# A change to a kernel

A Trainium2 kernel in Tile for eight cores. Each change is traced through the code before it is run; then its result is given, and at the end why.

## The inputs

From the reference program:

~~~python
kernel_name = 'mk_perceiver_d1_seqx_r4_7af662'
~~~

The reference program's inputs, by name, type and shape, before any split over the cores:

~~~text
x: bfloat16 [64, 32, 256]
ctx_1024: bfloat16 [64, 257, 256]
L0_xattn_Wq: bfloat16 [256, 256]
L0_xattn_bq: bfloat16 [256]
L0_xattn_Wk: bfloat16 [256, 256]
L0_xattn_bk: bfloat16 [256]
L0_xattn_Wv: bfloat16 [256, 256]
L0_xattn_bv: bfloat16 [256]
L0_xattn_Wo: bfloat16 [256, 256]
L0_xattn_bo: bfloat16 [256]
L0_attn_ln1_w: bfloat16 [256]
L0_attn_ln2_w: bfloat16 [256]
L0_attn_time_decay: bfloat16 [256]
L0_attn_time_first: bfloat16 [256]
L0_attn_time_mix_k: bfloat16 [256]
L0_attn_time_mix_v: bfloat16 [256]
L0_attn_time_mix_r: bfloat16 [256]
L0_attn_W_key: bfloat16 [256, 256]
L0_attn_W_value: bfloat16 [256, 256]
L0_attn_W_recept: bfloat16 [256, 256]
L0_attn_W_out: bfloat16 [256, 256]
L0_attn_time_mix_k2: bfloat16 [256]
L0_attn_time_mix_r2: bfloat16 [256]
L0_attn_W_key2: bfloat16 [256, 1024]
L0_attn_W_value2: bfloat16 [1024, 256]
L0_attn_W_recept2: bfloat16 [256, 256]
L0_ffn_w_gate: bfloat16 [8, 256]
L0_ffn_W1: bfloat16 [8, 256, 1024]
L0_ffn_b1: bfloat16 [8, 1024]
L0_ffn_W2: bfloat16 [8, 1024, 256]
L0_ffn_b2: bfloat16 [8, 256]
~~~

## The kernel

This version passes the check below. Parts that the changes do not touch are left out, as marked.

~~~python
import contextlib
from concourse import bass, mybir
from concourse.masks import make_identity
from concourse.kernels.custom_comms.mesh import tile_mesh_allgather_device
F32 = mybir.dt.float32
BF = mybir.dt.bfloat16
I32 = mybir.dt.int32
U32 = mybir.dt.uint32
ALU = mybir.AluOpType
ACT = mybir.ActivationFunctionType
AX = mybir.AxisListType
CORES = ("core_a", "core_b", "hbm")
NB, T, C = 8, 32, 256
NK = 257
NE, HID = 8, 1024
E20 = 485165195.40979
EM20 = 2.061153622438558e-09
A_ = "L0_attn_"
def input_shard_spec():
    return {"x": (CORES, None, None), "ctx_1024": (CORES, None, None)}
def kernel(tc, ins, outs):
    nc = tc.nc
    V, S, G, PE, SY = nc.vector, nc.scalar, nc.gpsimd, nc.tensor, nc.sync
    x_in = ins["x"][:, :, :].flatten_outer_dims()
    ctx_in = ins["ctx_1024"][:, :, :].flatten_outer_dims()
    out = outs[0][:, :, :].flatten_outer_dims()
    with contextlib.ExitStack() as es:
        cst = es.enter_context(tc.sbuf_pool(name="cst", bufs=1))
        wk = es.enter_context(tc.sbuf_pool(name="wk", bufs=2))
        ps = es.enter_context(tc.psum_pool(name="ps", bufs=1))
        def ptile(shape, tag, dt=F32):
            return ps.tile(shape, dt, tag=tag, bufs={"pj": 2, "S": 4, "pv": 1, "tr": 1}[tag], name=tag)
        def pj(shape, dt=F32):
            return ptile(shape, "pj", dt)
        def ct(shape, dt, name, **kw):
            return cst.tile(shape, dt, name=name, **kw)
        def wt(shape, dt, name, bufs=2, tag=None):
            return wk.tile(shape, dt, tag=tag or name, bufs=bufs, name=name)
        x_sb = ct([128, 2, C], BF, "x_sb")
        SY.dma_start(out=x_sb[:], in_=x_in.rearrange("(n p) c -> p n c", p=128))
        cT = ct([128, 2, NB * NK + 8], BF, "cT", tag="cT")
        ctail = ct([128, 2, 16], BF, "ctail")
        for r0, r1 in ((0, 272), (272, 528), (528, 1040), (1040, 2048)):
            SY.dma_start_transpose(out=cT[:, :, r0:r1], in_=ctx_in[r0:r1, :])
        last_sy = [SY.dma_start_transpose(out=ctail[:], in_=ctx_in[2040:2056, :])]
        def wload(eng, name, tag):
            t = wt([128, 2, C], BF, name + "_ld", 2, tag)
            eng.dma_start(out=t[:], in_=ins[name][:, :].rearrange("(o p) c -> p o c", p=128))
            return t
        Wk_ld = wload(S, "L0_xattn_Wk", "den")
        S.preload_act_table_set("natural_log_exp_and_others")
        Wq_ld = wload(S, "L0_xattn_Wq", "num")
        Wv_ld = wload(S, "L0_xattn_Wv", "ev")
        bqrow = ct([2, 128], BF, "bqrow")
        G.dma_start(out=bqrow[:], in_=ins["L0_xattn_bq"][:].rearrange("(c p) -> c p", p=128))
        ident = ct([128, 128], BF, "ident")
        make_identity(nc, ident[:])
        identf = ct([128, 128], F32, "identf")
        G.tensor_copy(identf[:], ident[:])
        mask4 = ct([128, 2, 4], F32, "mask4")
        V.memset(mask4[:], 0.25)
        G.affine_select(out=mask4[:], in_=mask4[:], compare_op=ALU.is_ge, fill=0.0, base=0,
                        pattern=[[-64, 2], [-16, 4]], channel_multiplier=1)
        G.affine_select(out=mask4[:], in_=mask4[:], compare_op=ALU.is_ge, fill=0.0, base=15,
                        pattern=[[64, 2], [16, 4]], channel_multiplier=-1)
        m4 = ct([128, 4], F32, "m4")
        V.tensor_tensor(m4[:], mask4[:, 0, :], mask4[:, 1, :], ALU.add)
        rowm = ct([128, 2], F32, "rowm")
        V.memset(rowm[:], 0.0)
        V.memset(rowm[0:64, 0:1], 1.0)
        V.memset(rowm[64:128, 1:2], 1.0)
        eps = ct([128, 3], F32, "eps")
        V.memset(eps[:, 0:1], 1e-5)
        V.memset(eps[:, 1:2], 1e-11 / (1.0 + 1e-6))
        V.memset(eps[:, 2:3], 1e-6)
        Vb = [ct([128, 2, 16, 17], BF, f"Vb{b}") for b in range(NB)]
        for t in Vb:
            G.memset(t[:, :, :, 16:17], 1.0)
        hacc = ct([128, 2, 2], F32, "hacc")
        V.memset(hacc[:], 0.0)
        for r in range(4):
            G.affine_select(out=hacc[:], in_=hacc[:], compare_op=ALU.not_equal, fill=1.0, base=-32 * r,
                            pattern=[[-1, 2], [-2, 2]], channel_multiplier=1)
        hsel = ct([128, 2, 2, 4], F32, "hsel")
        V.tensor_copy(hsel[:], hacc[:].unsqueeze(3).to_broadcast([128, 2, 2, 4]))
        plz = [ct([128, 4, 32], BF, f"plz{n}") for n in range(2)]
        for t in plz:
            V.memset(t[:], 0.0)
        vnA = [A_ + n for n in ("ln1_w", "time_mix_k", "time_mix_v", "time_mix_r", "time_mix_k2", "time_mix_r2", "ln2_w")]
        vnB = ["L0_xattn_bv", "L0_xattn_bo", A_ + "time_decay", A_ + "time_first"]
        vrA = ct([2 * len(vnA), 128], BF, "vrA")
        vrB = ct([2 * len(vnB), 128], BF, "vrB")
        for i, n in enumerate(vnA):
            G.dma_start(out=vrA[2 * i:2 * i + 2, :], in_=ins[n][:].rearrange("(c p) -> c p", p=128))
        wr = {}
        small = ct([128, 4, 2, C], BF, "smallraw", tag="W1_6")
        def rload(n, t=None, **kw):
            k, m = ins[n].shape
            if t is None:
                t = ct([128, k // 128, m], BF, n + "_sb", **kw)
            with tc.issue_after(last_sy[0].ins):
                last_sy[0] = SY.dma_start(out=t[:], in_=ins[n][:, :].rearrange("(c p) m -> p c m", p=128))
            wr[n] = t
        for k, n in enumerate(("W_key", "W_value", "W_recept")):
            rload(A_ + n, small[:, k, :, :])
        for i, n in enumerate(vnB):
            with tc.issue_after(last_sy[0].ins):
                last_sy[0] = SY.dma_start(out=vrB[2 * i:2 * i + 2, :], in_=ins[n][:].rearrange("(c p) -> c p", p=128))
        Wo_ld = wload(G, "L0_xattn_Wo", "vs")
        rload(A_ + "W_key2", tag="W1last")
        rload(A_ + "W_recept2", small[:, 3, :, :])
        for n in ("W_out", "W_value2"):
            rload(A_ + n)
        b1pad = ct([128, HID], BF, "b1pad")
        b2pad = ct([128, C], BF, "b2pad")
        gaterow = ct([NE, C], BF, "gaterow")
        W1s, W2s = [None] * NE, [None] * NE
        halves = [(e, w) for e in range(6) for w in range(2)] + [(6, 1), (7, 1), (6, 0), (7, 0)]
        def load_half(i):
            e, w = halves[i]
            with tc.issue_after(last_sy[0].ins):
                if w == 0:
                    t = ct([128, 2, HID], BF, f"W1_{e}", tag="W1last" if e == NE - 1 else f"W1_{e}")
                    last_sy[0] = SY.dma_start(out=t[:], in_=ins["L0_ffn_W1"][e, :, :].rearrange("(c p) m -> p c m", p=128))
                    W1s[e] = t
                else:
                    t = ct([128, 8, C], BF, f"W2_{e}")
                    last_sy[0] = SY.dma_start(out=t[:], in_=ins["L0_ffn_W2"][e, :, :].rearrange("(c p) m -> p c m", p=128))
                    W2s[e] = t
        def wT(ld, eng, name, tag):
            t = ct([128, 2, 256], BF, name + "_T")
            tp = ptile([128, 2, 256], tag, BF)
            for c in range(2):
                for o in range(2):
                    PE.transpose(tp[:, c, o * 128:(o + 1) * 128], ld[:, o, c * 128:(c + 1) * 128], ident[:])
            eng(t[:], tp[:])
            return t
        tp = ptile([128, 2], "tr", BF)
        PE.transpose(tp[:], bqrow[:], ident[0:2, 0:2])
        bqT = ct([128, 2], F32, "bqT")
        V.tensor_copy(bqT[:], tp[:])
        cen = ct([128, 2, C], BF, "cen")
        G.memset(cen[:], -1.0 / C)
        for c in range(2):
            G.tensor_tensor(cen[:, c, c * 128:(c + 1) * 128], ident[:], cen[:, c, c * 128:(c + 1) * 128], ALU.add)
        P_ = {"cen": cen}
        xmv = [ct([128, 2], F32, f"xmv{n}") for n in range(2)]
        xst = [ct([128, 6], F32, f"xst{n}") for n in range(2)]
        xrs = [ct([128, 1], F32, f"xrs{n}") for n in range(2)]
        xn = [ct([128, C], BF, f"xn{n}") for n in range(2)]
        WkT = wT(Wk_ld, S.copy, "Wk", "tr")
        WqT = wT(Wq_ld, S.copy, "Wq", "S")
        Qm = [ct([128, 2, 4, 4, T], BF, f"Qm{n}") for n in range(2)]
        def query(n):
            V.bn_stats(xst[n][:], x_sb[:, n, :])
            V.bn_aggr(xmv[n][:], xst[n][:])
            S.activation(xrs[n][:], xmv[n][:, 1:2], ACT.Ln, bias=eps[:, 0:1])
            S.activation(xrs[n][:], xrs[n][:], ACT.Exp, scale=-0.5)
            V.tensor_scalar(xn[n][:], x_sb[:, n, :], xmv[n][:, 0:1], xrs[n][:], ALU.subtract, ALU.mult)
            tp = ptile([128, 2, 128], "pv", BF)
            for c in range(2):
                PE.transpose(tp[:, c, :], xn[n][:, c * 128:(c + 1) * 128], ident[:])
            xnT = wt([128, 2, 128], BF, "xnT", 2, "O")
            V.tensor_copy(xnT[:], tp[:])
            qps = ptile([128, 2, 128], "S")
# ... lines 166 to 168 left out
            QT = wt([128, 2, 128], BF, "QT", 2, "OT")
            for h in range(2):
                V.tensor_scalar(QT[:, h, :], qps[:, h, :], bqT[:, h:h + 1], None, ALU.add)
            for j in range(4):
                V.tensor_scalar(Qm[n][:, :, :, j, :], QT[:].rearrange("p h (b t) -> p h b t", t=T), m4[:, j:j + 1], None, ALU.mult)
        query(0)
        WvT = wT(Wv_ld, V.tensor_copy, "Wv", "S")
        SLn = [ct([128, 4, 4], F32, f"SLn{n}") for n in range(2)]
        VL = [ct([128, 16, 17], BF, f"VL{n}") for n in range(2)]
        def last_keys(bs):
            nb, n, k0 = len(bs), bs[0] // 4, bs[0] % 4
            clast = cT[:, :, bs[0] * NK + NK - 1:bs[-1] * NK + NK:NK]
            klp = ptile([128, 2, nb], "pv")
            for h in range(2):
                for c in range(2):
                    PE.matmul(klp[:, h, :], WkT[:, c, h * 128:(h + 1) * 128], clast[:, c, :], start=c == 0, stop=c == 1)
            KLm = wt([128, 2, nb, 2], BF, f"KLm{nb}")
            for g in range(2):
                V.tensor_scalar(KLm[:, :, :, g], klp[:], rowm[:, g:g + 1], None, ALU.mult)
            slp = ptile([128, nb, 2, 2], "tr")
            for k in range(nb):
                for h in range(2):
                    PE.matmul(slp[:, k, :, h], Qm[n][:, h, k0 + k, :, :].rearrange("p j t -> p (j t)"), KLm[:, h, k, :],
                              start=True, stop=True)
            V.tensor_scalar(SLn[n][:, k0:k0 + nb, :], slp[:].rearrange("p b g h -> p b (g h)"), -1.0, None, ALU.mult)
        clxs = [ct([128, 2, 4, 32], BF, f"clx{n}") for n in range(2)]
        def last_cols(n):
            clast = cT[:, :, 4 * n * NK + NK - 1:(4 * n + 3) * NK + NK:NK]
            G.tensor_copy(clxs[n][:], clast.unsqueeze(3).to_broadcast([128, 2, 4, 32]))
            G.tensor_copy(VL[n][:, :, 16], hsel[:].rearrange("p a g j -> p (a g j)"))
        def last_values(n):
            clx = clxs[n]
            vlp = ptile([128, C], "pv")
            for c in range(2):
                PE.matmul(vlp[:], clx[:, c, :, :].rearrange("p b r -> p (b r)"), WvT[:, c, :], start=c == 0, stop=c == 1)
            hv = hsel[:].rearrange("p a g j -> p (a g j)")
            V.tensor_tensor(VL[n][:, :, 0:16], vlp[:].rearrange("p (h d) -> p h d", d=16),
                            hv.unsqueeze(2).to_broadcast([128, 16, 16]), ALU.mult)
        nmall = [ct([128, 4, 4], F32, f"nmall{n}") for n in range(2)]
        def attn_batch(b):
            n, b4 = b // 4, b % 4
            KT = wt([128, 2, 256], BF, "KT")
            kp = pj([128, 2, 256])
            for h in range(2):
                for c in range(2):
                    PE.matmul(kp[:, h, :], WkT[:, c, h * 128:(h + 1) * 128],
                              cT[:, c, NK * b:NK * b + 256], start=c == 0, stop=c == 1)
            S.copy(KT[:], kp[:])
            sp = [ptile([128, 2, 256], "S") for g in range(2)]
            for h in range(2):
                for g in range(2):
                    PE.matmul(sp[g][:, h, :], Qm[n][64 * g:64 * g + 64, h, b4, :, :].rearrange("p j t -> p (j t)"),
                              KT[64 * g:64 * g + 64, h, :], start=True, stop=True)
            P = wt([128, 4, 256], BF, "P", 3)
            for g in range(2):
                mx = wt([128, 2], F32, "mx", 4)
                V.tensor_reduce(mx[:], sp[g][:], AX.X, ALU.max, negate=True)
                V.tensor_tensor(nmall[n][:, b4, 2 * g:2 * g + 2], mx[:], SLn[n][:, b4, 2 * g:2 * g + 2], ALU.min)
                for h in range(2):
                    i = 2 * g + h
                    S.activation(P[:, i, :], sp[g][:, h, :], ACT.Exp, bias=nmall[n][:, b4, i:i + 1])
            PT = wt([128, 8, 128], BF, "PT", 8)
            with tc.issue_after(last_sy[0].ins):
                last_sy[0] = SY.dma_start_transpose(out=PT[:], in_=P[:].rearrange("p a k -> p (a k)"))
            vp = pj([128, 2, 256])
            for k in range(2):
                for c in range(2):
                    PE.matmul(vp[:, k, :], cT[:, c, NK * b + k * 128:NK * b + k * 128 + 128], WvT[:, c, :],
                              start=c == 0, stop=c == 1)
            V.tensor_copy(Vb[b][:, :, :, 0:16], vp[:].rearrange("p k (h d) -> p k h d", d=16))
            return PT
        def attn_out(n, pts, tag):
            pl = wt([128, 4, 4], F32, "pl")
            V.tensor_tensor(pl[:], nmall[n][:], SLn[n][:], ALU.subtract)
            S.activation(plz[n][:, :, 0:4], pl[:], ACT.Exp)
            tp = ptile([128, 128], "tr", BF)
            PE.transpose(tp[:], plz[n][:].rearrange("p b r -> p (b r)"), ident[:])
            plT = wt([128, 128], BF, "plT")
            V.tensor_copy(plT[:], tp[:])
            pv = ptile([128, 16, 17], tag)
            for b4 in range(4):
                for h in range(16):
                    hh, g, j = h // 8, (h // 4) % 2, h % 4
                    i = 2 * g + hh
                    for k in range(2):
                        PE.matmul(pv[32 * b4:32 * b4 + 32, h, :], pts[b4][:, 2 * i + k, j * 32:j * 32 + 32],
                                  Vb[n * 4 + b4][:, k, h, :], start=h + k == 0, stop=False)
            for j in range(4):
                for b4 in range(4):
                    r = slice(32 * b4, 32 * b4 + 32)
                    PE.matmul(pv[r, j:16:4, :], plT[r, j * 32:j * 32 + 32], VL[n][r, j:16:4, :], start=False, stop=j == 3)
            rec = wt([128, 16], F32, "rec")
            V.reciprocal(rec[:], pv[:, :, 16])
            O = wt([128, C], BF, "O")
            V.tensor_tensor(O[:].rearrange("p (h d) -> p h d", d=16), pv[:, :, 0:16],
                            rec[:].unsqueeze(2).to_broadcast([128, 16, 16]), ALU.mult)
            return O
        RS1 = (1.0 + 1e-6) ** -0.5
        hTs, Xs, h2Ts = [], [], []
        for n in range(2):
            hTs.append(ct([128, 2, 4, 33], BF, f"hT{n}"))
            h2Ts.append(ct([128, 2, 4, 33], BF, f"h2T{n}"))
            Xs.append(ct([128, 2, 2, 4, 33], F32, f"X{n}"))
        def prep_small():
            mean = ct([128, 128], BF, "mean")
            G.memset(mean[:], 1.0 / C)
            P_["mean"] = mean
            for t in hTs + h2Ts:
                G.memset(t[:, :, :, 0:1], 0.0)
            for t in Xs:
                G.memset(t[:, :, :, :, 0:1].rearrange("p a c b o -> p (a c b) o"), 0.0)
        def prep_vec():
            vA = ct([128, len(vnA), 2], F32, "vA")
            tp = ptile([128, 2 * len(vnA)], "S", BF)
            PE.transpose(tp[:], vrA[:], ident[0:2 * len(vnA), 0:2 * len(vnA)])
            V.tensor_copy(vA[:].rearrange("p a b -> p (a b)"), tp[:])
            fac = ct([128, 5, 2, 2], F32, "fac")
            onem = ct([128, 5, 2], F32, "onem")
            V.tensor_scalar(onem[:], vA[:, 1:6, :], -1.0, 1.0, ALU.mult, ALU.add)
            for lo, hi, ln, sc in ((0, 3, 0, RS1), (3, 5, 6, 1.0)):
                lnb = vA[:, ln:ln + 1, :].to_broadcast([128, hi - lo, 2])
                V.scalar_tensor_tensor(fac[:, lo:hi, 0, :], vA[:, 1 + lo:1 + hi, :], sc, lnb, ALU.mult, ALU.mult)
                V.scalar_tensor_tensor(fac[:, lo:hi, 1, :], onem[:, lo:hi, :], sc, lnb, ALU.mult, ALU.mult)
            P_["fac"] = fac
        def mixw(wname, i):
            w, fac = wr[A_ + wname], P_["fac"]
            m = w.shape[2]
            r = ct([128, 2, 2, m], BF, wname + "_mx")
            for c in range(2):
                for s in range(2):
                    G.tensor_tensor(r[:, c, s, :], w[:, c, :], fac[:, i, s, c:c + 1].to_broadcast([128, m]), ALU.mult)
            P_[wname] = r
        def prep_vec2():
            vB = ct([128, len(vnB), 2], F32, "vB")
            tp = ptile([128, 2 * len(vnB)], "S", BF)
            PE.transpose(tp[:], vrB[:], ident[0:2 * len(vnB), 0:2 * len(vnB)])
            V.tensor_copy(vB[:].rearrange("p a b -> p (a b)"), tp[:])
            P_["u"] = vB[:, 3, :]
            bvb = ct([128, 2, 2, 128], BF, "bvb")
            for k in range(2):
                for c in range(2):
                    G.tensor_copy(bvb[:, k, c, :], vB[:, k, c:c + 1].to_broadcast([128, 128]))
            P_["bvb"] = bvb
            ewt = ct([128, 2], F32, "ewt")
            S.activation(ewt[:], vB[:, 2, :], ACT.Exp)
            V.tensor_scalar(ewt[:], ewt[:], -1.0, -20.0, ALU.mult, ALU.max)
            ew = ct([128, 2], F32, "ew")
            S.activation(ew[:], ewt[:], ACT.Exp)
# ... lines 317 to 320 left out
            for c in range(2):
                V.tensor_scalar(D0[:, :, c, :, 1:33],
                                ones32[:].unsqueeze(1).unsqueeze(1).to_broadcast([128, 2, 4, 32]),
                                ew[:, c:c + 1], None, ALU.mult)
            P_["D0"] = D0
        def prep_wo():
            cen = P_["cen"]
            WocT = ct([128, 2, C], BF, "WocT")
            tp = ptile([128, 2, C], "S")
            for c in range(2):
                for o in range(2):
                    PE.matmul(tp[:, c, :], Wo_ld[:, o, c * 128:(c + 1) * 128], cen[:, o, :], start=o == 0, stop=o == 1)
            S.copy(WocT[:], tp[:])
            xresc = [ct([128, C], F32, f"xresc{n}") for n in range(2)]
            for n in range(2):
                V.tensor_scalar(xresc[n][:], x_sb[:, n, :], xmv[n][:, 0:1], None, ALU.subtract)
            P_.update(WocT=WocT, xresc=xresc)
        def prep_wo2():
            P_["WoT"] = wT(Wo_ld, V.tensor_copy, "Wo", "S")
        cwpad = ct([128, 2, 128], BF, "cwpad")
# ... lines 341 to 344 left out
        yts = [ct([128, 2, 2, 128], BF, f"yt{k}") for k in range(2)]
        def prep_b():
            iot32 = ct([128, 128], I32, "iot32")
            G.iota(iot32[:], pattern=[[1, 128]], base=1, channel_multiplier=0)
# ... lines 349 to 369 left out
            tp = ptile([128, 2, 8], "tr", BF)
# ... lines 371 to 375 left out
        OTs, Us = [None, None], [None, None]
        def rstd(var, e, name):
            r = wt([128, 128], F32, name, 4, "rs")
            S.activation(r[:], var, ACT.Ln, bias=eps[:, e:e + 1])
            S.activation(r[:], r[:], ACT.Exp, scale=-0.5)
            return r
        def bc2(r):
            return r[:].unsqueeze(1).to_broadcast([128, 2, 128])
        def chain(n, O):
            a = (lambda sh, dt=F32: ptile(sh, "pv", dt)) if n == 0 else (lambda sh, dt=F32: ptile(sh, "pj", dt))
            b = (lambda sh, dt=F32: ptile(sh, "tr", dt)) if n == 0 else (lambda sh, dt=F32: ptile(sh, "S", dt))
            mean, u_ = P_["mean"], P_["u"]
            hT, h2T, X = hTs[n], h2Ts[n], Xs[n]
            r4 = lambda t: t.rearrange("p c (b t) -> p c b t", t=32)
            def meansq(src, name):
                sq = wt([128, 2, 128], BF, "sq")
                S.activation(sq[:], src, ACT.Square)
                var = b([128, 128])
                for c in range(2):
                    PE.matmul(var[:], mean[:], sq[:, c, :], start=c == 0, stop=c == 1)
                return var
            OT = wt([128, 2, 128], BF, "OT")
# ... lines 398 to 421 left out
            G.tensor_tensor(xnl[:], x1s[:], bc2(rx), ALU.mult)
            def mixmm(dst, W, m, h):
                k = 0
                for c in range(2):
                    for s in range(2):
                        PE.matmul(dst, W[:, c, s, m * 128:(m + 1) * 128], h[:, c, :, 1 - s:33 - s], start=k == 0, stop=k == 3)
                        k += 1
# ... lines 429 to 437 left out
            E = wt([128, 2, 2, 128], F32, "E")
# ... lines 439 to 498 left out
            for o in range(2):
                for ht in range(8):
                    PE.matmul(v2[:, o, :], wr[A_ + "W_value2"][:, ht, o * 128:(o + 1) * 128], k2[:, ht, :], start=ht == 0, stop=ht == 7)
            ch = wt([128, 2, 128], F32, "ch", 2, "ev")
            V.tensor_tensor(ch[:], v2[:], z[:], ALU.mult)
            x3 = wt([128, 2, 128], BF, "x3")
            V.tensor_tensor(x3[:], ch[:], xx[:], ALU.add)
            U = wt([128, 2, 128], F32, "U")
            G.tensor_tensor(U[:], ch[:], x2s[:], ALU.add)
            Us[n] = U
            xc = a([128, 2, 128])
# ... lines 510 to 515 left out
            V.tensor_tensor(xbT[:], xc[:], bc2(rs3), ALU.mult)
            lp = a([128, NE])
            for c in range(2):
                PE.matmul(lp[:], xbT[:, c, :], P_["gT"][:, c, :], start=c == 0, stop=c == 1)
            tp = b([128, 2, 128], BF)
            for c in range(2):
                PE.transpose(tp[:, c, :], xbT[:, c, :], ident[:])
            S.copy(xbt[:, n, :], tp[:].rearrange("p c t -> p (c t)"))
            lg = wt([128, NE], F32, "lg")
            V.tensor_copy(lg[:], lp[:])
            top = wt([128, 8], F32, "top")
            V.max(top[:], lg[:])
            ix = wt([128, 8], U32, "ix")
            V.max_index(ix[:], top[:], lg[:])
            ixf = wt([128, 2], F32, "ixf")
            V.tensor_copy(ixf[:], ix[:, 0:2])
            sel = wt([128, NE], F32, "sel")
            V.tensor_scalar(sel[:], P_["iot8"][:], ixf[:, 0:1], None, ALU.is_equal)
            V.scalar_tensor_tensor(Ab[:, n, :], P_["iot8"][:], ixf[:, 1:2], sel[:], ALU.is_equal, ALU.add)
            rp = b([128, NE])
            PE.matmul(rp[:], P_["tri"][:], Ab[:, n, :], start=True, stop=True)
            V.scalar_tensor_tensor(rk[:, n, :], rp[:], 1.0, Ab[:, n, :], ALU.add, ALU.mult)
            nt = wt([128, 1], F32, "nt")
            G.tensor_scalar(nt[:], top[:, 0:1], -1.0, None, ALU.mult)
            ex = wt([128, NE], F32, "ex")
            esum = wt([128, 1], F32, "esum")
            S.activation(ex[:], lg[:], ACT.Exp, bias=nt[:], accum_out=esum[:])
            V.reciprocal(esum[:], esum[:])
            V.scalar_tensor_tensor(cwall[:, n, :], ex[:], esum[:], Ab[:, n, :], ALU.mult, ALU.mult)
            cwb = wt([128, NE], BF, "cwb")
            G.tensor_copy(cwb[:], cwall[:, n, :])
            tp = a([NE, 128], BF)
            PE.transpose(tp[:], cwb[:], ident[:])
            V.tensor_copy(cwpad[0:NE, n, :], tp[:])
        pts = []
        prep_small()
        last_keys([0, 1, 2, 3])
        last_cols(0)
        G.tensor_copy(cT[:, :, 2048:2056], ctail[:, :, 8:16])
        last_cols(1)
        for b in range(NB):
            pts.append(attn_batch(b))
            load_half(b)
            if b == 0:
# ... lines 560 to 571 left out
                mixw("W_recept2", 4)
            if b == 3:
                last_values(1)
            if b == 4:
                prep_wo2()
            if b == 5:
                O0 = attn_out(0, pts[0:4], "pv")
            if b == 7:
                O1 = attn_out(1, pts[4:8], "S")
        for i in range(NB, 2 * NE):
            load_half(i)
        prep_b()
        chain(0, O0)
        chain(1, O1)
        cp = ptile([1, 2, NE], "tr")
        PE.matmul(cp[:].rearrange("o n e -> o (n e)"), P_["onec"][:], Ab[:].rearrange("p n e -> p (n e)"), start=True, stop=True)
        cf = ct([1, NE], F32, "cf")
        V.tensor_copy(cf[:], cp[:, 0, :])
        V.tensor_tensor(cf[:], cp[:, 1, :], cf[:], ALU.max)
        ci = ct([1, NE], I32, "ci")
        V.tensor_scalar(ci[:], cf[:], 1.0, None, ALU.max)
        for eng, num in ((PE, 2), (S, 4), (V, 4)):
            regs = [eng.alloc_register(f"cnt{num}_{e}") for e in range(NE)]
            eng.load(regs, ci[0:1, 0:NE])
            for e in range(0, NE, 2):
                eng.move_shape([eng.shape_register(e), eng.shape_register(e + 1)],
                               [[(1, regs[e]), (128, num)], [(1, regs[e + 1]), (128, num)]])
        def dyn(eng, ap, e):
            return ap.shape_from_register(eng.shape_register(e))
        comb = ptile([128, 2, C], "pv")
        for n in range(2):
            for c in range(2):
                PE.matmul(comb[:, n, :], OTs[n][:, c, :], P_["WoT"][:, c, :], start=n + c == 0, stop=False)
            for c in range(2):
                PE.matmul(comb[:, n, :], P_["bvb"][:, 0, c, :], P_["WoT"][:, c, :], start=False, stop=False)
                PE.matmul(comb[:, n, c * 128:(c + 1) * 128], P_["bvb"][:, 1, c, :], ident[:], start=False, stop=False)
            for c in range(2):
                PE.matmul(comb[:, n, c * 128:(c + 1) * 128], Us[n][:, c, :], identf[:], start=False, stop=False)
            PE.matmul(comb[:, n, :], cwpad[:, n, :], b2pad[:], start=False, stop=False)
        ob = ct([128, 2, C], BF, "ob")
        iotb = P_["iotb"]
        for e in range(NE):
            Pd = wt([128, 2, 128], BF, "Pd", 3)
            Pw = wt([128, 2, 128], BF, "Pw", 3)
            for n in range(2):
                V.tensor_scalar(Pd[:, n, :], iotb[:], rk[:, n, e:e + 1], None, ALU.is_equal)
            for n in range(2):
                V.tensor_scalar(Pw[:, n, :], iotb[:], rk[:, n, e:e + 1], cwall[:, n, e:e + 1], ALU.is_equal, ALU.mult)
            xp = pj([128, 2, 2, 128])
            for c in range(2):
                for n in range(2):
                    PE.matmul(xp[:, c, n, :], xbt[:, n, c * 128:(c + 1) * 128], Pd[:, n, :], start=True, stop=True)
            xs = wt([128, 2, 2, 128], BF, "xs", 2, "KT")
            V.tensor_copy(dyn(V, xs[:], e), dyn(V, xp[:], e))
            h1 = []
            for u in range(4):
                hp = ptile([128, 2, 2, 128], "S")
                for q in range(2):
                    ht = u * 2 + q
                    PE.matmul(dyn(PE, hp[:, q, :, :], e), b1pad[:, ht * 128:(ht + 1) * 128], dyn(PE, P_["esel"][:, e, :, :], e),
                              start=True, stop=False)
                    for c in range(2):
                        PE.matmul(dyn(PE, hp[:, q, :, :], e), W1s[e][:, c, ht * 128:(ht + 1) * 128], dyn(PE, xs[:, c, :, :], e),
                                  start=False, stop=c == 1)
                if u % 2 == 0:
                    h1.append(wt([128, 4, 2, 128], BF, "h1", 8, "PT"))
                S.activation(dyn(S, h1[u // 2][:, u % 2 * 2:u % 2 * 2 + 2, :, :], e), dyn(S, hp[:], e), ACT.Gelu)
            yp = pj([128, 2, 2, 128])
            for d in range(2):
                for ht in range(8):
                    PE.matmul(dyn(PE, yp[:, d, :, :], e), W2s[e][:, ht, d * 128:(d + 1) * 128], dyn(PE, h1[ht // 4][:, ht % 4, :, :], e),
                              start=ht == 0, stop=ht == 7)
            yt = yts[e % 2]
            V.tensor_copy(dyn(V, yt[:], e), dyn(V, yp[:], e))
            tp = ptile([128, 2, 384], "tr", BF)
            for n in range(2):
                PE.transpose(tp[:, n, 0:128], Pw[:, n, :], ident[:])
                for d in range(2):
                    PE.transpose(tp[:, n, 128 + d * 128:256 + d * 128], yt[:, d, n, :], ident[:])
            pyt = wt([128, 2, 512], BF, "pyt", 3, "P")
            V.tensor_copy(pyt[:, :, 0:384], tp[:])
            for n in range(2):
                PE.matmul(comb[:, n, :], pyt[:, n, 0:128], pyt[:, n, 128:384], start=False, stop=e == NE - 1 and n == 1)
        V.tensor_tensor(ob[:], comb[:], x_sb[:], ALU.add)
        every = ct([128, 8, 2 * C], BF, "every", tag="cT")
        tile_mesh_allgather_device(tc, every[:], ob[:].rearrange("p n c -> p (n c)"), "R p f -> S p R f",
                                   replica_groups=[list(range(8))])
        SY.dma_start(out=out.rearrange("(r n p) c -> p r n c", r=8, p=128),
                     in_=every[:].rearrange("p r (n c) -> p r n c", n=2))
~~~

## The check

Each version is built for the chip and then run in the instruction-level simulator with its race detector on. The run must end, and the outputs must be finite and agree with the reference within bounds. A version can fail by a data race, a semaphore race, a deadlock, NaN or inf, wrong values, a read of memory that it has not written, or a refusal by the build. The simulator fills memory that was never written with NaN and refuses most reads of bytes that still belong to an earlier tile. Tile gives a tile its slot at its first write; tiles of one tag take their slots in the order in which the code first writes them, while other ready work may be reordered; a deadlock over slots is found when the kernel is built.

## Change 1, to the kernel above

~~~diff
--- before.py
+++ after.py
@@ -16,11 +16,199 @@
 E20 = 485165195.40979
 EM20 = 2.061153622438558e-09
 A_ = "L0_attn_"
+class VT:
+    def __init__(self, rec, shape, alloc, psum, prev):
+        self.rec, self.shape, self.alloc, self.psum, self.prev = rec, list(shape), alloc, psum, prev
+        self.real, self.acc = None, []
+    def __getitem__(self, idx):
+        return VAP(self, idx, [])
+    def get(self):
+        if self.real is None:
+            self.real = self.alloc()
+        return self.real
+class VAP:
+    def __init__(self, vt, idx, chain, tok=None, scale=1.0):
+        self.vt, self.idx, self.chain, self.tok, self.scale = vt, idx, chain, tok, scale
+    def region(self):
+        idx = self.idx if isinstance(self.idx, tuple) else (self.idx,)
+        out = []
+        for d, n in enumerate(self.vt.shape):
+            i = idx[d] if d < len(idx) else slice(None)
+            if isinstance(i, slice):
+                lo, hi, st = i.indices(n)
+                out.append((lo, hi, st))
+            else:
+                out.append((i, i + 1, 1))
+        return out
+    @property
+    def shape(self):
+        idx = self.idx if isinstance(self.idx, tuple) else (self.idx,)
+        ints = [d for d, i in enumerate(idx) if not isinstance(i, slice)]
+        return [-(-(hi - lo) // st) for d, (lo, hi, st) in enumerate(self.region()) if d not in ints]
+    def size(self):
+        n = 1
+        for lo, hi, st in self.region()[1:]:
+            n *= max(1, -(-(hi - lo) // st))
+        return n * self.scale
+    def _add(self, name, a, k):
+        return VAP(self.vt, self.idx, self.chain + [(name, a, k)], self.tok, self.scale)
+    def __getitem__(self, idx):
+        return self._add("__getitem__", (idx,), {})
+    def rearrange(self, *a, **k):
+        return self._add("rearrange", a, k)
+    def unsqueeze(self, *a, **k):
+        return self._add("unsqueeze", a, k)
+    def to_broadcast(self, *a, **k):
+        return self._add("to_broadcast", a, k)
+    def dyn(self, reg, tok):
+        r = self._add("shape_from_register", (reg,), {})
+        r.tok, r.scale = tok, 40 / 128
+        return r
+    def get(self):
+        ap = self.vt.get()[self.idx]
+        for name, a, k in self.chain:
+            ap = getattr(ap, name)(*a, **k)
+        return ap
+class Op:
+    __slots__ = ("i", "eng", "fn", "dur", "lat", "deps", "succ", "prio", "npred", "est", "dma", "start")
+class Recorder:
+    def __init__(self, tc, engines):
+        self.tc, self.ops, self.engines, self.lastdma = tc, [], engines, None
+    def proxy(self, name):
+        return Proxy(self, name)
+    def add(self, eng, fn, reads, writes, dur, lat, dma=0, after=()):
+        o = Op()
+        o.i, o.eng, o.fn, o.dur, o.lat, o.dma = len(self.ops), eng, fn, dur, lat, dma
+        o.deps, o.succ = {}, []
+        for a in after:
+            o.deps[a.i] = 0
+        for ap, wr in [(a, False) for a in reads] + [(a, True) for a in writes]:
+            vt, reg = ap.vt, ap.region()
+            if vt.prev is not None:
+                for p, _, _ in vt.prev.acc:
+                    o.deps[p.i] = 1
+            for p, pr, pw in vt.acc:
+                if p is o:
+                    continue
+                if vt.psum:
+                    if wr or pw or p.eng != eng:
+                        o.deps[p.i] = 1
+                elif (wr or pw) and all(a0 < b1 and b0 < a1 for (a0, a1, _), (b0, b1, _) in zip(reg, pr)):
+                    o.deps[p.i] = 1
+            vt.acc.append((o, reg, wr))
+            if ap.tok is not None:
+                o.deps[ap.tok.i] = 1
+        self.ops.append(o)
+        return o
+    def lag(self, p, o):
+        if p.eng == o.eng and not p.dma:
+            return 0
+        return p.lat
+    def schedule(self):
+        ops = self.ops
+        for o in ops:
+            o.npred, o.est = len(o.deps), 0.0
+            for d in o.deps:
+                ops[d].succ.append(o)
+        for o in reversed(ops):
+            o.prio = o.dur + o.dma + max((self.lag(o, s) + s.prio for s in o.succ), default=0)
+        ready = {e: [] for e in self.engines}
+        free = {e: 0.0 for e in self.engines}
+        for o in ops:
+            if o.npred == 0:
+                ready[o.eng].append(o)
+        dmafree, order = 0.0, []
+        while len(order) < len(ops):
+            best = None
+            for e, l in ready.items():
+                if l:
+                    t = max(free[e], min(o.est for o in l))
+                    if best is None or t < best[0]:
+                        best = (t, e)
+            t, e = best
+            o = max((o for o in ready[e] if o.est <= t), key=lambda o: (o.prio, -o.i))
+            ready[e].remove(o)
+            o.start = t
+            end = free[e] = t + o.dur
+            if o.dma:
+                dmafree = max(dmafree, end + 700) + o.dma
+                end = dmafree
+            order.append(o)
+            for s in o.succ:
+                lag = self.lag(o, s) if s.deps[o.i] else 0
+                s.est = max(s.est, (end if s.deps[o.i] else free[e]) + lag)
+                s.npred -= 1
+                if s.npred == 0:
+                    ready[s.eng].append(s)
+        return order
+    def emit(self):
+        last = {}
+        for o in self.schedule():
+            if o.eng in last:
+                with self.tc.issue_after(last[o.eng].ins):
+                    r = o.fn()
+            else:
+                r = o.fn()
+            if r is not None:
+                last[o.eng] = r
+        return last
+def res(a):
+    if isinstance(a, VAP):
+        return a.get()
+    if isinstance(a, (list, tuple)):
+        return type(a)(res(x) for x in a)
+    return a
+SBUF_FP32 = 1.0417
+class Proxy:
+    def __init__(self, rec, name):
+        self.rec, self.name, self.eng = rec, name, rec.engines[name]
+    def __getattr__(self, m):
+        def call(*a, **k):
+            aps = [x for x in a if isinstance(x, VAP)]
+            writes = [k["out"]] if "out" in k and isinstance(k["out"], VAP) else aps[:1] if "out" not in k else []
+            if "accum_out" in k:
+                writes.append(k["accum_out"])
+            reads = [x for x in aps if not any(x is w for w in writes)]
+            reads += [v for kk, v in k.items() if isinstance(v, VAP) and kk not in ("out", "accum_out")]
+            after, dma = (), 0
+            e = self.name
+            n = max([x.size() for x in writes] + ([x.size() for x in reads[:1]] if m != "matmul" else []) + [1])
+            f32 = any(x.vt.psum or x.vt.f32 for x in reads + writes)
+            if m.startswith("dma_start"):
+                dur = {"sy": 60, "s": 60, "g": 600}[e]
+                dma = 900 * n / 1024 if m.endswith("transpose") else 100 + 1570 * n / 2048
+                lat = 950
+                if e == "sy":
+                    after = (self.rec.lastdma,) if self.rec.lastdma else ()
+            elif e == "pe":
+                four = m == "matmul" and reads[0].vt.f32
+                dur, lat = max(27, n / 1.25 * (4 if four else 1)), 200
+            elif e == "s":
+                dur, lat = 50 + 0.836 * n + (0 if any(x.vt.psum for x in reads) else 43) + (93 if isinstance(k.get("bias"), VAP) else 0), 160
+            elif e == "v":
+                dur, lat = 66 + n * SBUF_FP32 * (1 if f32 or m in ("tensor_reduce", "bn_stats") else 0.25 if "scalar" in m else 0.5), 150
+                if "scan" in m:
+                    dur = 66 + 2 * n * SBUF_FP32
+                if m == "memset":
+                    dur = 60 + n / 4
+            else:
+                per = {"memset": 0.88, "tensor_copy": 0.88, "tensor_tensor": 2.1, "tensor_scalar": 3.6, "affine_select": 0.9}.get(m, 1.0)
+                dur, lat = 100 + per * n, 160
+            rec, eng = self.rec, self.eng
+            def fn():
+                return getattr(eng, m)(*[res(x) for x in a], **{kk: res(v) for kk, v in k.items()})
+            o = rec.add(e, fn, reads, writes, dur, lat, dma, after)
+            if e == "sy" and dma:
+                rec.lastdma = o
+            return o
+        return call
 def input_shard_spec():
     return {"x": (CORES, None, None), "ctx_1024": (CORES, None, None)}
 def kernel(tc, ins, outs):
     nc = tc.nc
-    V, S, G, PE, SY = nc.vector, nc.scalar, nc.gpsimd, nc.tensor, nc.sync
+    engines = {"v": nc.vector, "s": nc.scalar, "g": nc.gpsimd, "pe": nc.tensor, "sy": nc.sync}
+    rec = Recorder(tc, engines)
+    V, S, G, PE, SY = [rec.proxy(e) for e in ("v", "s", "g", "pe", "sy")]
     x_in = ins["x"][:, :, :].flatten_outer_dims()
     ctx_in = ins["ctx_1024"][:, :, :].flatten_outer_dims()
     out = outs[0][:, :, :].flatten_outer_dims()
@@ -28,33 +216,45 @@
         cst = es.enter_context(tc.sbuf_pool(name="cst", bufs=1))
         wk = es.enter_context(tc.sbuf_pool(name="wk", bufs=2))
         ps = es.enter_context(tc.psum_pool(name="ps", bufs=1))
+        slots = {}
+        def vtile(pool, shape, dt, tag, bufs, psum):
+            hist = slots.setdefault(tag, [])
+            k = len(hist)
+            prev = hist[k - bufs] if k >= bufs else None
+            t = VT(rec, shape, lambda: pool.tile(shape, dt, tag=f"{tag}.{k % bufs}", bufs=1, name=f"{tag}_{k % bufs}"), psum, prev)
+            t.f32 = dt == F32
+            hist.append(t)
+            return t
         def ptile(shape, tag, dt=F32):
-            return ps.tile(shape, dt, tag=tag, bufs={"pj": 2, "S": 4, "pv": 1, "tr": 1}[tag], name=tag)
+            return vtile(ps, shape, dt, "ps_" + tag, {"pj": 2, "S": 4, "pv": 1, "tr": 1}[tag], True)
         def pj(shape, dt=F32):
             return ptile(shape, "pj", dt)
-        def ct(shape, dt, name, **kw):
-            return cst.tile(shape, dt, name=name, **kw)
+        def ct(shape, dt, name, tag=None):
+            return vtile(cst, shape, dt, "c_" + (tag or name), 1, False)
         def wt(shape, dt, name, bufs=2, tag=None):
-            return wk.tile(shape, dt, tag=tag or name, bufs=bufs, name=name)
+            tag = tag or name
+            wbufs.setdefault(tag, bufs)
+            return vtile(wk, shape, dt, "w_" + tag, wbufs[tag], False)
+        wbufs = {}
         x_sb = ct([128, 2, C], BF, "x_sb")
         SY.dma_start(out=x_sb[:], in_=x_in.rearrange("(n p) c -> p n c", p=128))
         cT = ct([128, 2, NB * NK + 8], BF, "cT", tag="cT")
         ctail = ct([128, 2, 16], BF, "ctail")
         for r0, r1 in ((0, 272), (272, 528), (528, 1040), (1040, 2048)):
             SY.dma_start_transpose(out=cT[:, :, r0:r1], in_=ctx_in[r0:r1, :])
-        last_sy = [SY.dma_start_transpose(out=ctail[:], in_=ctx_in[2040:2056, :])]
+        SY.dma_start_transpose(out=ctail[:], in_=ctx_in[2040:2056, :])
         def wload(eng, name, tag):
             t = wt([128, 2, C], BF, name + "_ld", 2, tag)
             eng.dma_start(out=t[:], in_=ins[name][:, :].rearrange("(o p) c -> p o c", p=128))
             return t
         Wk_ld = wload(S, "L0_xattn_Wk", "den")
-        S.preload_act_table_set("natural_log_exp_and_others")
+        nc.scalar.preload_act_table_set("natural_log_exp_and_others")
         Wq_ld = wload(S, "L0_xattn_Wq", "num")
         Wv_ld = wload(S, "L0_xattn_Wv", "ev")
         bqrow = ct([2, 128], BF, "bqrow")
         G.dma_start(out=bqrow[:], in_=ins["L0_xattn_bq"][:].rearrange("(c p) -> c p", p=128))
         ident = ct([128, 128], BF, "ident")
-        make_identity(nc, ident[:])
+        rec.add("g", lambda: make_identity(nc, ident[:].get()), [], [ident[:]], 620, 160)
         identf = ct([128, 128], F32, "identf")
         G.tensor_copy(identf[:], ident[:])
         mask4 = ct([128, 2, 4], F32, "mask4")
@@ -98,14 +298,12 @@
             k, m = ins[n].shape
             if t is None:
                 t = ct([128, k // 128, m], BF, n + "_sb", **kw)
-            with tc.issue_after(last_sy[0].ins):
-                last_sy[0] = SY.dma_start(out=t[:], in_=ins[n][:, :].rearrange("(c p) m -> p c m", p=128))
+            SY.dma_start(out=t[:], in_=ins[n][:, :].rearrange("(c p) m -> p c m", p=128))
             wr[n] = t
         for k, n in enumerate(("W_key", "W_value", "W_recept")):
             rload(A_ + n, small[:, k, :, :])
         for i, n in enumerate(vnB):
-            with tc.issue_after(last_sy[0].ins):
-                last_sy[0] = SY.dma_start(out=vrB[2 * i:2 * i + 2, :], in_=ins[n][:].rearrange("(c p) -> c p", p=128))
+            SY.dma_start(out=vrB[2 * i:2 * i + 2, :], in_=ins[n][:].rearrange("(c p) -> c p", p=128))
         Wo_ld = wload(G, "L0_xattn_Wo", "vs")
         rload(A_ + "W_key2", tag="W1last")
         rload(A_ + "W_recept2", small[:, 3, :, :])
@@ -118,15 +316,14 @@
         halves = [(e, w) for e in range(6) for w in range(2)] + [(6, 1), (7, 1), (6, 0), (7, 0)]
         def load_half(i):
             e, w = halves[i]
-            with tc.issue_after(last_sy[0].ins):
-                if w == 0:
-                    t = ct([128, 2, HID], BF, f"W1_{e}", tag="W1last" if e == NE - 1 else f"W1_{e}")
-                    last_sy[0] = SY.dma_start(out=t[:], in_=ins["L0_ffn_W1"][e, :, :].rearrange("(c p) m -> p c m", p=128))
-                    W1s[e] = t
-                else:
-                    t = ct([128, 8, C], BF, f"W2_{e}")
-                    last_sy[0] = SY.dma_start(out=t[:], in_=ins["L0_ffn_W2"][e, :, :].rearrange("(c p) m -> p c m", p=128))
-                    W2s[e] = t
+            if w == 0:
+                t = ct([128, 2, HID], BF, f"W1_{e}", tag="W1last" if e == NE - 1 else f"W1_{e}")
+                SY.dma_start(out=t[:], in_=ins["L0_ffn_W1"][e, :, :].rearrange("(c p) m -> p c m", p=128))
+                W1s[e] = t
+            else:
+                t = ct([128, 8, C], BF, f"W2_{e}")
+                SY.dma_start(out=t[:], in_=ins["L0_ffn_W2"][e, :, :].rearrange("(c p) m -> p c m", p=128))
+                W2s[e] = t
         def wT(ld, eng, name, tag):
             t = ct([128, 2, 256], BF, name + "_T")
             tp = ptile([128, 2, 256], tag, BF)
@@ -228,8 +425,7 @@
                     i = 2 * g + h
                     S.activation(P[:, i, :], sp[g][:, h, :], ACT.Exp, bias=nmall[n][:, b4, i:i + 1])
             PT = wt([128, 8, 128], BF, "PT", 8)
-            with tc.issue_after(last_sy[0].ins):
-                last_sy[0] = SY.dma_start_transpose(out=PT[:], in_=P[:].rearrange("p a k -> p (a k)"))
+            SY.dma_start_transpose(out=PT[:], in_=P[:].rearrange("p a k -> p (a k)"))
             vp = pj([128, 2, 256])
             for k in range(2):
                 for c in range(2):
@@ -590,14 +786,21 @@
         V.tensor_tensor(cf[:], cp[:, 1, :], cf[:], ALU.max)
         ci = ct([1, NE], I32, "ci")
         V.tensor_scalar(ci[:], cf[:], 1.0, None, ALU.max)
-        for eng, num in ((PE, 2), (S, 4), (V, 4)):
-            regs = [eng.alloc_register(f"cnt{num}_{e}") for e in range(NE)]
-            eng.load(regs, ci[0:1, 0:NE])
-            for e in range(0, NE, 2):
-                eng.move_shape([eng.shape_register(e), eng.shape_register(e + 1)],
-                               [[(1, regs[e]), (128, num)], [(1, regs[e + 1]), (128, num)]])
-        def dyn(eng, ap, e):
-            return ap.shape_from_register(eng.shape_register(e))
+        toks = {}
+        def shapes(e, num):
+            eng = engines[e]
+            def fn():
+                regs = [eng.alloc_register(f"cnt{num}{e}_{x}") for x in range(NE)]
+                eng.load(regs, ci[0:1, 0:NE].get())
+                for x in range(0, NE, 2):
+                    r = eng.move_shape([eng.shape_register(x), eng.shape_register(x + 1)],
+                                       [[(1, regs[x]), (128, num)], [(1, regs[x + 1]), (128, num)]])
+                return r
+            toks[e] = rec.add(e, fn, [ci[:]], [], 1500, 0)
+        for e, num in (("pe", 2), ("s", 4), ("v", 4)):
+            shapes(e, num)
+        def dyn(p, ap, e):
+            return ap.dyn(p.eng.shape_register(e), toks[p.name])
         comb = ptile([128, 2, C], "pv")
         for n in range(2):
             for c in range(2):
@@ -654,7 +857,8 @@
                 PE.matmul(comb[:, n, :], pyt[:, n, 0:128], pyt[:, n, 128:384], start=False, stop=e == NE - 1 and n == 1)
         V.tensor_tensor(ob[:], comb[:], x_sb[:], ALU.add)
         every = ct([128, 8, 2 * C], BF, "every", tag="cT")
-        tile_mesh_allgather_device(tc, every[:], ob[:].rearrange("p n c -> p (n c)"), "R p f -> S p R f",
+        rec.emit()
+        tile_mesh_allgather_device(tc, every[:].get(), ob[:].get().rearrange("p n c -> p (n c)"), "R p f -> S p R f",
                                    replica_groups=[list(range(8))])
-        SY.dma_start(out=out.rearrange("(r n p) c -> p r n c", r=8, p=128),
-                     in_=every[:].rearrange("p r (n c) -> p r n c", n=2))
+        nc.sync.dma_start(out=out.rearrange("(r n p) c -> p r n c", r=8, p=128),
+                          in_=every[:].get().rearrange("p r (n c) -> p r n c", n=2))
~~~

### Trace

1. Hunks in diff order.
 - New classes `VT`, `VAP`, `Op`, `Recorder`, `Proxy`: they record calls, schedule them, and issue the real builder calls later.
 - `V, S, G, PE, SY` become proxies.
 - `vtile` splits each tag into `tag.{k % bufs}` with `bufs=1`, for SBUF tags and the PSUM tags pj, S, pv, tr.
 - `last_sy` and its `issue_after` blocks go, at weight loads, vector loads, `load_half` and the PT transpose.
 - `make_identity` becomes a recorded closure; the table preload is issued directly.
 - Shape registers are set in `shapes`; `dyn` carries a token.
 - `rec.emit()` runs before the allgather; the final DMA uses `nc.sync`.

2. Does deferral lose hardware ordering? The recorder decides the order in which calls reach Tile, and `emit` chains each engine's calls in that order with `issue_after`. Every real call still passes through real tiles, so the semaphores follow the emitted order. The danger is therefore a missed dependency that reverses a writer and a reader. `add` compares regions: `elif (wr or pw) and all(a0 < b1 and b0 < a1 ...)`. A region comes from the first index only, and chained views (`rearrange`, a second `[...]`) leave it unchanged, so it can be too wide but not too narrow for nonnegative indices. Strided `cT[:, :, 256:1028:257]` is treated as the whole span 256 to 1028, which also covers its loads.

3. Are reads and writes classified correctly? Positional calls take `aps[:1]` as the write. `V.max_index(ix[:], top[:], lg[:])` writes ix and reads two. `scalar_tensor_tensor(fac, vA, sc, lnb, ...)` writes fac. `affine_select(out=mask4[:], in_=mask4[:])` uses the keyword branch. The softmax call has `bias=nt[:]` in reads and `accum_out=esum[:]` in writes. For `tensor_tensor(cf[:], cp[...], cf[:], ALU.max)` the two `cf[:]` are separate objects, so the second stays a read; `if p is o: continue` prevents a self edge. These hold.

4. PSUM accumulation order. For a PSUM tile the test is `if wr or pw or p.eng != eng`, with no region test, so every matmul follows every earlier matmul on its tile. In `attn_out` the first, `start=h + k == 0`, stays first in each 32-partition quadrant, and the middle h=8 and final j=3 matmuls follow. The comb group starts at n=c=0, and its last product at e=7, n=1 remains last. The Trainium skill states that `first_mm` clears a whole bank per quadrant; no clear can move past another matmul here. Cross-engine accesses to one tile are also ordered, reads included.

5. Slots. PSUM becomes pj.0-1, S.0-3, pv.0, tr.0: eight tags of one buffer, 2+4+1+1 = 8 banks, as before. Largest shapes are [128,2,256] fp32 = 2048 bytes, and tr's [128,2,384] bf16 = 1536. SBUF slots are each the maximum over fewer tiles, so growth does not arise on printed tags; `wbufs` keeps the first count.

6. Can a slot be reused before its old tile is finished? `prev = hist[k - bufs]`, and each access adds edges from all of `prev.acc` recorded so far. A read of the old tile recorded after the new tile's write would escape. Trips: S batch 0 takes two tiles and their reads are recorded before batch 1 needs the slots. PT k=0..7 holds the eight transposes; `attn_out` reads them all before h1's k=8. At e=0, h1 takes k=8,9; e=3 takes 14,15; e=7 takes 22,23 against 14,15, long read. Tag O: xnT uses earlier positions; O0 and O1 occupy the two slots and both chains come afterward.

7. `W1last` and `W1_6` deserve care. `load_half(15)` for W1_7 and `load_half(14)` for W1_6 are recorded before the chains. The old tiles are raw W_key2 and the `smallraw` block. `mixw("W_recept2", 4)` copies into `_mx` within the batch loop; the other mixw calls fall in left-out lines 560-571. The printed index scheme, five factors, fits all five being scaled there. Nothing printed reads the raw weights in a chain, though lines 439-498 are left out.

8. `small[:, k, :, :]` is now a VAP in `wr`, and `mixw` asks `w.shape[2]`. The property drops integer dimension 1: [128, 2, 256], giving 256. `W_key2` is a VT with a list shape. `t[:]` on a VAP chains a getitem. Legal.

9. Removed `issue_after` blocks on SY. `after = (self.rec.lastdma,)` links every SY DMA to the previous one, and `emit` adds an edge from each engine's last instruction. Thus the SY order is the code order. Can that order deadlock? `schedule` emits a topological order: the SY chain, data edges and slot edges all point to earlier recorded operations, so engine-queue edges follow one common sequence. No cycle can appear for covered accesses.

10. Shape registers. `ci` is written by V, and each `shapes` reads `ci[:]`, so it follows. Each `dyn` view carries `toks[p.name]`, giving `o.deps[ap.tok.i] = 1`; no dynamic operation precedes its engine's setup. `p.eng` is the real engine object. Four `move_shape` calls run for x=0,2,4,6 in the closure; `last` takes the final result, whose `.ins` is read next. What `move_shape` returns is not printed, so this remains a builder question.

11. Late lookup. The `call` function binds its own `a` and `k`, and the lambda in `vtile` binds its own `k`, `bufs`, `tag`; no loop variable is shared. `make_identity` has `[ident[:]]` as writes, and transposes read `ident`, so they wait. If it returns None, `last` merely keeps the older instruction.

12. Tail. `rec.emit()` precedes `every[:].get()`, so `every` takes `c_cT.0` after all cT accesses were emitted; `ob` has its real tile from the emitted add. The final DMA reads `every` through a real tile after the allgather writes it. prep_b, prep_vec2, query and part of chain are partly left out; their view methods cannot be checked.

13. Weighing. No printed line yields a certain failure. The riskiest new access is the reused single-buffer slot: an old-tile read recorded after its replacement could make the build find a cycle, and `for p, _, _ in vt.prev.acc` closes it for every printed use. Secondary risks are `.ins` on `move_shape`'s result and an unseen view method. The forecast is a pass.

Verdict before the run: it passes the check (chance of passing: 76 in 100).

### Result

The version passed the check.

## Why change 1 passed

A near version deadlocked:

~~~text
concourse.bass_interp.DeadlockException: Deadlock detected!
Tile w_Pw_0_1732 (needed by I-1733, InstTensorScalarPtr from kernel.py::199) is waiting for a slot of tag 'w_Pw.0' of pool 'wk' (bufs=1); all of that tag's slots are held by w_Pw_0_1434.
If the tiles on a line above must be live at the same time, raise bufs= for their tag or give some of them another tag.
Core 0, ins I-1738, InstTensorScalarPtr from kernel.py::199 deadlocked waiting for instruction I-1733, InstTensorScalarPtr from kernel.py::199 to start in instruction I-1738
[cut]
~~~

From that version to this one:

~~~diff
--- before.py
+++ after.py
@@ -85,5 +85,5 @@
         for ap, wr in [(a, False) for a in reads] + [(a, True) for a in writes]:
             vt, reg = ap.vt, ap.region()
-            if vt.prev is not None and not vt.acc:
+            if vt.prev is not None:
                 for p, _, _ in vt.prev.acc:
                     o.deps[p.i] = 1
~~~

Each tag is now split into single-buffer slots, so a new tile can take its slot only after every access of the tile `bufs` positions earlier is done, and emitting those accesses first keeps any of them from waiting behind the new tile's write. `add` secures this, for the accesses recorded so far, with `if vt.prev is not None:` followed by `for p, _, _ in vt.prev.acc`, applied at every access. That rule is in the code.

`Pw` shows why. With `bufs` 3, e=0, 3 and 6 share `w_Pw.0`. Its two writes, `Pw[:, 0, :]` and `Pw[:, 1, :]`, do not overlap, so no edge joins them. The near version's `and not vt.acc` gave only the first recorded write the edges to the old tile; the n=1 write had none to the old tile's transposes. The list scheduler could then emit it early, and it would ask for the slot before the old tile's last reads were issued.

The message fits: `w_Pw_0_1732` waits for `w_Pw.0`, still held by `w_Pw_0_1434`, and another InstTensorScalarPtr waits behind I-1733. That I-1733 is the n=1 write, and that V was held ahead of work the old tile's readers needed, is likely; the cut message does not name it. Here both writes carry the edges.

On a chip. No chip run of this version is shown, and a pass in the simulator leaves that open.

The trace in hindsight. Step 6 decided it: "each access adds edges from all of `prev.acc`" is the property that the near version lacked. The trace never asked whether a second, disjoint write could be emitted ahead of the old tile's last reads, which is the real hazard; overtaking the new tile's first write does no harm by itself.

Step 13 is false: "an old-tile read recorded after its replacement ... `for p, _, _ in vt.prev.acc` closes it". That loop sees only accesses already recorded, as step 6 says; a read recorded later gets no edge from it.

These counts hold: eight PSUM banks, h1 positions 22 and 23 against 14 and 15, `load_half` 14 and 15. Steps 6, 7 and 12 lean on left-out lines. The pass settles `.ins` on the result of `move_shape` and the unseen view methods.

To carry over. When a recorder reorders calls over single-buffer slots, check that every access of a new tile, including a later write to a disjoint region, depends on all recorded accesses of the tile it replaces; an edge on the first access alone does not cover it.
